# Three-layer compressed field-interaction network with a three-layer MLP head

A Trainium2 kernel in raw Bass, and a series of changes to it. Each change is traced through the code, then its result is given.

The batch is handled in 32 steps of 64 examples. Pool gathers embedding rows into `x_rows[:, s % 2]`, SP (and ACT for one half of step 1) stores them to `scratch`, and DMAs reload them as `q_tile` and the shifted tiles of `spread`. DVE and Pool form field products in `p_l0`, the ring `p_dve` and `p_pool`, PE contracts them with weights into `acc0`, `acc1` and `acc2`, and ACT evicts with ReLU to feed the next layer. Sums over the embedding dimension go to `z` and, every second step, through an MLP that also uses `acc0`. Every hand-over between engines is a semaphore count, such as `x_stored`, `q_loaded`, `l0_used`, `dve_made` and `pool_used`.

## The inputs

The reference program's inputs, by name, type and shape:

~~~text
dense_ctx: float32 [2048, 16]
ids: int32 [2048, 32]
tbl_0: float32 [1000, 16]
tbl_1: float32 [125000, 16]
tbl_2: float32 [12500, 16]
tbl_3: float32 [1000, 16]
tbl_4: float32 [1000, 16]
tbl_5: float32 [1250, 16]
tbl_6: float32 [125000, 16]
tbl_7: float32 [125000, 16]
tbl_8: float32 [12500, 16]
tbl_9: float32 [1000, 16]
tbl_10: float32 [125000, 16]
tbl_11: float32 [12500, 16]
tbl_12: float32 [1250, 16]
tbl_13: float32 [12500, 16]
tbl_14: float32 [1250, 16]
tbl_15: float32 [125000, 16]
tbl_16: float32 [1250, 16]
tbl_17: float32 [12500, 16]
tbl_18: float32 [1000, 16]
tbl_19: float32 [1250, 16]
tbl_20: float32 [1000, 16]
tbl_21: float32 [1000, 16]
tbl_22: float32 [12500, 16]
tbl_23: float32 [125000, 16]
tbl_24: float32 [12500, 16]
tbl_25: float32 [12500, 16]
tbl_26: float32 [125000, 16]
tbl_27: float32 [1000, 16]
tbl_28: float32 [12500, 16]
tbl_29: float32 [1250, 16]
tbl_30: float32 [1000, 16]
tbl_31: float32 [1250, 16]
W_top1: float32 [208, 512]
b_top1: float32 [512]
W_top2: float32 [512, 256]
b_top2: float32 [256]
W_top3: float32 [256, 1]
L0_rec_W0: float32 [32, 32, 64]
L0_rec_W1: float32 [32, 64, 64]
L0_rec_W2: float32 [32, 64, 64]
~~~

## The kernel

This version passes the check below.

~~~python
from contextlib import ExitStack
import concourse.bass as bass
from concourse import mybir
import numpy as np
ALU = mybir.AluOpType
ACT = mybir.ActivationFunctionType
AX_X = mybir.AxisListType.X
F32 = mybir.dt.float32
I32 = mybir.dt.int32
P = 128
FIELDS = 32
DIM = 16
K = 64
BATCH = 2048
Q = P // FIELDS
SB = 64
STEPS = BATCH // SB
COLS = SB * DIM
BLK = COLS // 2
XI = COLS // Q // DIM
TILES = BATCH // P
C0 = 5
CP = C0 - 1
CL = FIELDS * K // P
NT = CL // 2
NA = CP
POOL_CHUNK = NT - 1
CD = CL - 1
RING = 10
SP_QUADS, ACT_QUADS = (0, 1), (2, 3)
ALL_QUADS = 0, 2, 1, 3
H1, H2 = 512, 256
DENSE = 16
TOP = K + DENSE
GROUPS_L1 = [(0, 3), (3, 2), (5, 2), (8, 3), (11, 3), (14, 2)]
GROUPS_L2 = [(0, 2), (2, 3), (5, 2), (8, 3), (11, 1), (12, 2), (14, 2)]
GROUPS_LAST = [(0, 2), (2, 3), (5, 2), (8, 3), (11, 1), (12, 2), (14, 1), (15, 1)]
A_USED = CD - (NT - NA)
POOL_AFTER_L1, POOL_AFTER_L2 = 9, 11
POOL_AFTER_L1_OF_0, POOL_AFTER_L2_OF_0 = 4, 14
L0_AFTER = 3
L0_OF_1_AFTER = 10, 13
L0_OF_2_AFTER = 7
GATHERED_BEFORE, THEN = 44, 4
MLP1_AFTER, MLP2_AFTER, MLP3_AFTER = 5, 5, 13
BUSY_BETWEEN, BUSY_BEHIND = 2, 4
BUSY_AT_END = 2, 1
LATE_MLP1_AFTER, LATE_MLP2_AFTER, LATE_MLP3_AFTER = 4, 15, 6
def gathers_before(s):
    return min(GATHERED_BEFORE + XI * s, XI * STEPS)
def sums_by_act(s):
    return s % 2 == 1 and s >= 5
def stored(s):
    return 32 * (s + 2)
def l0_by_dve(s):
    return min(2 * CP * (s + 1), 5 * CP)
def l0_by_pool(s):
    return CP * (s - 1) - CP // 2
def of_block(x, b):
    return x.rearrange("p (h b n) -> p b h n", h=2, b=2)[:, b]
def halves(acc):
    return acc.rearrange("p (h n) -> p h n", h=2)
def dve_slot(c):
    return c if c < POOL_CHUNK else c - 1
def dve_from(s, layer):
    if layer == 1:
        return max(0, 2 * CD * s - CD)
    return min(2 * CD * (s + 1), 2 * CD * STEPS - CD)
def pool_from(s, layer):
    if layer == 1:
        return max(0, 2 * s - 1)
    return min(2 * s + 2, 2 * STEPS - 1)
def build_kernel(nc, ids, table, first_row, dense_t, w0_mh, w0_hm, w1, w2, w_top1, b_top1, w_top2,
                 b_top2, w_top3, scratch, y):
    with ExitStack() as ctx:
        def sb(name, shape, dt=F32):
            return ctx.enter_context(nc.sbuf_tensor(name, shape, dt))
        def psum(name, shape, dt=F32):
            return ctx.enter_context(nc.psum_tensor(name, shape, dt))
        def sem(name):
            return ctx.enter_context(nc.semaphore(name))
        ids_s = sb("ids_s", [P, STEPS * XI], I32)
        first_s = sb("first_s", [P, 1], I32)
        x_rows = sb("x_rows", [P, 2, XI * DIM])
        spread = sb("spread", [P, 3, NT, COLS])
        q_tile = sb("q_tile", [P, COLS])
        p_dve = sb("p_dve", [P, RING, COLS])
        p_pool = sb("p_pool", [P, COLS])
        x_s = sb("x_s", [P, 2, COLS])
        p_l0 = sb("p_l0", [P, C0, COLS])
        out_l = sb("out_l", [P, 3, BLK])
        z = sb("z", [P, 2, 3, 2, SB // 2])
        z_all = sb("z_all", [P, 2, P])
        h1 = sb("h1", [P, H1 // P, P])
        h2 = sb("h2", [P, H2 // P, P])
        y_row = sb("y_row", [1, P])
        w0_b = sb("w0_b", [P, CP, K])
        w0_s = sb("w0_s", [P, C0, K])
        w1_s = sb("w1_s", [P, CL, K])
        w2_s = sb("w2_s", [P, CL, K])
        wt1 = sb("wt1", [P, 2, H1])
        wt2 = sb("wt2", [P, H1 // P, H2])
        wt3 = sb("wt3", [P, H2 // P])
        bt1 = sb("bt1", [P, H1 // P])
        bt2 = sb("bt2", [P, H2 // P])
        acc0 = psum("acc0", [P, BLK])
        acc1 = [psum(f"acc1_{u}", [P, BLK]) for u in range(2)]
        acc2 = psum("acc2", [P, BLK])
        xa = psum("xa", [P, COLS])
        xb = psum("xb", [P, COLS])
        ids_loaded = sem("ids_loaded")
        ids_rest_loaded = sem("ids_rest_loaded")
        w_loaded = sem("w_loaded")
        ids_ready = sem("ids_ready")
        w0_ready = sem("w0_ready")
        gathered = [sem(f"gathered{u}") for u in range(2)]
        x_stored = sem("x_stored")
        half_stored_by_act = sem("half_stored_by_act")
        q_loaded = sem("q_loaded")
        half_gathered = [[sem(f"half{b}_of_step{s}_gathered") for b in range(2)] for s in range(2)]
        half_q_loaded = [[sem(f"half{b}_of_step{s}_q_loaded") for b in range(2)] for s in range(2)]
        half_a_loaded = [[sem(f"half{b}_of_step{s}_a_loaded") for b in range(2)] for s in range(2)]
        a_loaded = [sem(f"a_loaded{u}") for u in range(3)]
        b_loaded = [sem(f"b_loaded{u}") for u in range(3)]
        l0_made = sem("l0_made")
        l0_made_by_dve = sem("l0_made_by_dve")
        squares_made = sem("squares_made")
        l0_used = sem("l0_used")
        dve_made = sem("dve_made")
        dve_used = sem("dve_used")
        pool_made = sem("pool_made")
        pool_used = sem("pool_used")
        x1s_ready = sem("x1s_ready")
        x2s_ready = sem("x2s_ready")
        x1a_ready = sem("x1a_ready")
        x1b_ready = sem("x1b_ready")
        x2a_ready = sem("x2a_ready")
        x2b_ready = sem("x2b_ready")
        out_ready = [sem(f"out{n}_ready") for n in range(3)]
        z_made = [sem(f"z{n}_made") for n in range(3)]
        z_moved = sem("z_moved")
        dense_loaded = sem("dense_loaded")
        mlp_made = sem("mlp_made")
        mlp_done = sem("mlp_done")
        y_stored = sem("y_stored")
        CONSTS = [
            (w0_s[:, 0:CP, :], w0_mh[0:CP * P].rearrange("(c p) k -> p c k", p=P)),
            (w0_b[:], w0_hm.rearrange("(c p) k -> p c k", p=P)),
            (w0_s[0:FIELDS, CP, :], w0_mh[CP * P:]),
            (w1_s[:], w1.rearrange("(c p) k -> p c k", p=P)),
            (w2_s[:], w2.rearrange("(c p) k -> p c k", p=P)),
            (wt2[:], w_top2.rearrange("(c p) n -> p c n", p=P)),
            (wt3[:], w_top3), (bt1[:], b_top1), (bt2[:], b_top2),
            (wt1[:, 0, :], w_top1[0:P]), (wt1[0:TOP, 1, :], w_top1[P:]),
        ]
        LOADED = 16 * len(CONSTS)
        FIRST_IDS = 2 * XI
        block = ctx.enter_context(nc.Block())
        def store_half_by(engine, s, b, signal):
            engine.wait_ge(half_gathered[s][b], 16 * XI // 2)
            n = XI // 2 * DIM
            for first in 0, FIELDS:
                dst = scratch[s, first:first + FIELDS, b * BLK:(b + 1) * BLK].rearrange(
                    "m (j n) -> m j n", j=Q)
                engine.dma_start(dst, x_rows[:, s, b * n:(b + 1) * n]).then_inc(signal, 16)
        def load_tiles_by(engine, s, first_tile, n, quads, signal):
            for q in quads:
                o = Q * first_tile + q + 1
                first = scratch[s, o:o + 1, :]
                src = bass.AP(first.tensor, first.offset, [[COLS, FIELDS], [Q * COLS, n], [1, COLS]])
                engine.dma_start(spread[q * FIELDS:(q + 1) * FIELDS, s % 3, first_tile:first_tile + n, :],
                                 src).then_inc(signal, 16)
        def load_half_by(engine, s, b, quads):
            cols = slice(b * BLK, (b + 1) * BLK)
            for q in quads:
                engine.dma_start(q_tile[q * FIELDS:(q + 1) * FIELDS, cols],
                                 scratch[s, 0:FIELDS, cols]).then_inc(half_q_loaded[s][b], 16)
            for i, n, signal in ((0, NA, half_a_loaded[s][0]),) if b == 0 else \
                    ((0, NA // 2, half_a_loaded[s][1]), (NA // 2, NA - NA // 2, a_loaded[s])):
                for q in quads:
                    o = Q * i + q + 1
                    first = scratch[s, o:o + 1, cols]
                    src = bass.AP(first.tensor, first.offset, [[COLS, FIELDS], [Q * COLS, n], [1, BLK]])
                    engine.dma_start(spread[q * FIELDS:(q + 1) * FIELDS, s, i:i + n, cols],
                                     src).then_inc(signal, 16)
        @block.sync
        def _(sp):
            def store_x(s):
                sp.wait_ge(gathered[s % 2], 16 * XI * (s // 2))
                for first in 0, FIELDS:
                    dst = scratch[s, first:first + FIELDS, :].rearrange("m (j n) -> (m j) n", j=Q)
                    sp.dma_start(dst, x_rows[:, s % 2, :]).then_inc(x_stored, 16)
            def load_half(s, b, quads):
                load_half_by(sp, s, b, quads)
            def load_a(s):
                if s >= 3:
                    sp.wait_ge(dve_made, dve_from(s - 3, 2) + A_USED)
                sp.wait_ge(x_stored, stored(s))
                load_tiles_by(sp, s, 0, NA, ALL_QUADS, a_loaded[s % 3])
            def load_b(s, quads):
                if s >= 3:
                    sp.wait_ge(dve_made, dve_from(s - 3, 2) + CD)
                    sp.wait_ge(pool_made, pool_from(s - 3, 2) + 1)
                load_tiles_by(sp, s, NA, NT - NA, quads, b_loaded[s % 3])
            def q_is_free(s):
                if s >= 1:
                    sp.wait_ge(l0_made_by_dve, l0_by_dve(s - 1))
                    sp.wait_ge(squares_made, 2 * s)
                if s >= 3:
                    sp.wait_ge(l0_made, l0_by_pool(s - 1))
            def load_q(s):
                q_is_free(s)
                for q in ALL_QUADS:
                    sp.dma_start(q_tile[q * FIELDS:(q + 1) * FIELDS, :],
                                 scratch[s, 0:FIELDS, :]).then_inc(q_loaded, 16)
            sp.dma_start(ids_s[:, 0:FIRST_IDS], ids[:, 0:FIRST_IDS]).then_inc(ids_loaded, 16)
            sp.dma_start(first_s[:], first_row).then_inc(ids_loaded, 16)
            sp.dma_start(ids_s[:, FIRST_IDS:], ids[:, FIRST_IDS:]).then_inc(ids_rest_loaded, 16)
            for dst, src in CONSTS:
                sp.dma_start(dst, src).then_inc(w_loaded, 16)
            for b in range(2):
                store_half_by(sp, 0, b, x_stored)
                sp.wait_ge(x_stored, 32 * (b + 1))
                load_half(0, b, SP_QUADS)
            load_b(0, SP_QUADS)
            store_half_by(sp, 1, 0, x_stored)
            sp.wait_ge(x_stored, 96)
            q_is_free(1)
            load_half(1, 0, ALL_QUADS)
            sp.wait_ge(half_stored_by_act, 32)
            load_half(1, 1, SP_QUADS)
            load_b(1, SP_QUADS)
            store_x(2)
            sp.wait_ge(x_stored, stored(2))
            load_q(2)
            load_a(2)
            for s in range(2, STEPS):
                load_b(s, ALL_QUADS)
                if s + 1 < STEPS:
                    store_x(s + 1)
                    load_a(s + 1)
                    load_q(s + 1)
        @block.gpsimd
        def _(pool):
            def gather(n):
                s, i = divmod(n, XI)
                if n == 0:
                    pool.wait_ge(ids_ready, 1)
                if n == FIRST_IDS:
                    pool.wait_ge(ids_ready, 2)
                if i == 0 and s >= 2:
                    pool.wait_ge(x_stored, stored(s - 2))
                if i == 0 and s == 3:
                    pool.wait_ge(half_stored_by_act, 32)
                nc.gpsimd.indirect_dma_start(
                    out=x_rows[:, s % 2, i * DIM:(i + 1) * DIM], out_offset=None, in_=table,
                    in_offset=bass.IndirectOffsetOnAxis(ap=ids_s[:, n:n + 1], axis=0),
                ).then_inc(half_gathered[s][i * 2 // XI] if s < 2 else gathered[s % 2], 16)
            def first_layer_products(s):
                pool.wait_ge(q_loaded, 16 * Q * (s - 1))
                pool.wait_ge(a_loaded[s % 3], 16 * Q * (s // 3 + 1))
                pool.wait_ge(l0_used, 2 * s)
                q = q_tile[:].rearrange("p (o n) -> p o n", o=1).broadcast_to([P, 2, COLS])
                for c in (0, 2) if s > 2 else (2,):
                    nc.gpsimd.tensor_tensor(p_l0[:, c:c + 2, :], spread[:, s % 3, c:c + 2, :],
                                            q, ALU.mult).then_inc(l0_made, 2)
            def product(s, layer):
                n = pool_from(s, layer)
                pool.wait_ge(x1s_ready if layer == 1 else x2s_ready, s + 1)
                if layer == 1:
                    pool.wait_ge(b_loaded[s % 3], 16 * Q * (s // 3 + 1))
                if n > 0:
                    pool.wait_ge(pool_used, n)
                nc.gpsimd.tensor_tensor(p_pool[:], spread[:, s % 3, POOL_CHUNK, :], x_s[:, layer - 1, :],
                                        ALU.mult).then_inc(pool_made, 1)
            def gathers(first, end):
                for n in range(min(first, XI * STEPS), min(end, XI * STEPS)):
                    gather(n)
            gathers(0, 3 * XI)
            product(0, 1)
            gathers(3 * XI, 3 * XI + THEN)
            product(1, 1)
            gathers(3 * XI + THEN, gathers_before(1))
            for s in range(1, STEPS):
                n = gathers_before(s)
                if s + 1 < STEPS:
                    first_layer_products(s + 1)
                if s > 1:
                    gathers(n, n + THEN)
                product(s - 1, 2)
                gathers(n + THEN if s > 1 else n, n + 2 * THEN if s > 1 else n + THEN)
                if s + 1 < STEPS:
                    product(s + 1, 1)
                gathers(n + 2 * THEN if s > 1 else n + THEN, n + XI)
            product(STEPS - 1, 2)
        @block.scalar
        def _(act):
            def relu_a(acc, signal):
                for b in range(2):
                    for to in 0, K:
                        last = nc.scalar.activation(of_block(xa[to:to + K, :], b),
                                                    halves(acc[b * K:(b + 1) * K, :]), ACT.Relu)
                last.then_inc(signal, 1)
            def relu_b(acc, signal):
                for b in range(2):
                    lo, hi = acc[b * K:b * K + FIELDS, :], acc[b * K + FIELDS:(b + 1) * K, :]
                    for q in range(Q):
                        last = nc.scalar.activation(of_block(xb[q * FIELDS:(q + 1) * FIELDS, :], b),
                                                    halves(hi if q % 2 == 0 else lo), ACT.Relu)
                last.then_inc(signal, 1)
            def relu_s(acc, layer, signal):
                for b in range(2):
                    for to in 0, K:
                        last = nc.scalar.activation(of_block(x_s[to:to + K, layer - 1, :], b),
                                                    halves(acc[b * K:(b + 1) * K, :]), ACT.Relu)
                last.then_inc(signal, 1)
            def squares(s):
                act.wait_ge(q_loaded, 16 * Q * (s - 1))
                act.wait_ge(l0_used, 2 * s)
                nc.scalar.activation(p_l0[0:FIELDS, CP, :], q_tile[0:FIELDS, :],
                                     ACT.Square).then_inc(squares_made, 2)
            def half_squares(s, b):
                act.wait_ge(half_q_loaded[s][b], 16 * Q)
                if s > 0:
                    act.wait_ge(l0_used, 2 * s)
                cols = slice(b * BLK, (b + 1) * BLK)
                nc.scalar.activation(p_l0[0:FIELDS, CP, cols], q_tile[0:FIELDS, cols],
                                     ACT.Square).then_inc(squares_made, 1)
            def x1_a(s):
                if s == 1:
                    act.wait_ge(dve_made, POOL_CHUNK)
                if s >= 2:
                    act.wait_ge(dve_made, dve_from(s - 2, 2) + POOL_CHUNK)
                act.wait_ge(l0_used, 2 * (s + 1))
                relu_a(acc0, x1a_ready)
            def x1_s(s):
                if s > 0:
                    act.wait_ge(pool_made, pool_from(s - 1, 1) + 1)
                relu_s(acc0, 1, x1s_ready)
            def out_0(s):
                if s > 0:
                    act.wait_ge(z_made[0], s)
                nc.scalar.activation(out_l[:, 0, :], acc0[:], ACT.Relu).then_inc(out_ready[0], 1)
            def sums_0(s, part):
                act.wait_ge(out_ready[0], s + 1)
                for i in range(part * SB // 4, (part + 1) * SB // 4):
                    cols = out_l[:, 0, i * DIM:(i + 1) * DIM]
                    last = nc.scalar.activation(cols, cols, ACT.Relu,
                                                accum_out=z[:, s // 2 % 2, 0, 1, i:i + 1])
                if part == 1:
                    last.then_inc(z_made[0], 1)
            def x1_b(s):
                if s == 1:
                    act.wait_ge(dve_made, CD)
                if s >= 2:
                    act.wait_ge(dve_made, dve_from(s - 2, 2) + CD)
                relu_b(acc0, x1b_ready)
            def x2_a(s):
                act.wait_ge(dve_used, dve_from(s, 1) + CD)
                if s == 0:
                    act.wait_ge(pool_used, 1)
                if s + 1 < STEPS:
                    act.wait_ge(dve_made, dve_from(s + 1, 1) + POOL_CHUNK)
                else:
                    act.wait_ge(dve_made, dve_from(s - 1, 2) + POOL_CHUNK)
                relu_a(acc1[s % 2], x2a_ready)
            def x2_b(s):
                if s + 1 < STEPS:
                    act.wait_ge(dve_made, dve_from(s + 1, 1) + CD)
                else:
                    act.wait_ge(dve_made, dve_from(s - 1, 2) + CD)
                relu_b(acc1[s % 2], x2b_ready)
            def x2_s(s):
                if s > 0:
                    act.wait_ge(pool_made, pool_from(s - 1, 2) + 1)
                relu_s(acc1[s % 2], 2, x2s_ready)
            def out_1(s):
                if s > 0:
                    act.wait_ge(z_made[1], s)
                nc.scalar.activation(out_l[:, 1, :], acc1[s % 2][:], ACT.Relu).then_inc(out_ready[1], 1)
            def out_2(s):
                act.wait_ge(dve_used, dve_from(s, 2) + CD)
                if s > 0:
                    act.wait_ge(z_made[2], s)
                nc.scalar.activation(out_l[:, 2, :], acc2[:], ACT.Relu).then_inc(out_ready[2], 1)
            def move_sums(t, to, k, n):
                to_cols = z_all[to:to + K, k, :].rearrange("p (u h b i) -> p b u h i", u=2, h=2, b=2)
                for b in range(2):
                    last = nc.scalar.activation(
                        to_cols[:, b], z[b * K:(b + 1) * K, t % 2, n].rearrange("p u (h i) -> p u h i", h=2),
                        ACT.Copy)
                return last
            def move_z01(t):
                act.wait_ge(z_made[0], 2 * (t + 1))
                move_sums(t, 0, 0, 0)
                act.wait_ge(z_made[1], 2 * (t + 1))
                move_sums(t, K, 0, 1)
            def move_z2(t):
                act.wait_ge(z_made[2], 2 * (t + 1))
                move_sums(t, 0, 1, 2).then_inc(z_moved, 1)
            def load_dense(t):
                act.dma_start(z_all[K:TOP, 1, :], dense_t[:, t * P:(t + 1) * P]).then_inc(dense_loaded, 16)
            def mlp1(t):
                act.wait_ge(mlp_made, 3 * t + 1)
                for n in range(H1 // P):
                    last = nc.scalar.activation(h1[:, n, :], acc0[:, n * P:(n + 1) * P], ACT.Relu,
                                                bias=bt1[:, n:n + 1])
                last.then_inc(mlp_done, 1)
                if t + 1 < TILES:
                    load_dense(t + 1)
            def mlp2(t):
                act.wait_ge(mlp_made, 3 * t + 2)
                for n in range(H2 // P):
                    last = nc.scalar.activation(h2[:, n, :], acc0[:, n * P:(n + 1) * P], ACT.Relu,
                                                bias=bt2[:, n:n + 1])
                last.then_inc(mlp_done, 1)
            def mlp3(t):
                act.wait_ge(mlp_made, 3 * t + 3)
                if t > 0:
                    act.wait_ge(y_stored, 16 * t)
                nc.scalar.activation(y_row[:], acc0[0:1, 0:P], ACT.Copy).then_inc(mlp_done, 1)
                act.wait_ge(mlp_done, 3 * t + 3)
                act.dma_start(y[:, t * P:(t + 1) * P], y_row[:]).then_inc(y_stored, 16)
            load_dense(0)
            for b in range(2):
                act.wait_ge(x_stored, 32 * (b + 1))
                load_half_by(act, 0, b, ACT_QUADS)
                if b == 1:
                    load_tiles_by(act, 0, NA, NT - NA, ACT_QUADS, b_loaded[0])
                half_squares(0, b)
            act.wait_ge(w_loaded, LOADED)
            x1_a(0)
            x1_s(0)
            out_0(0)
            for s in range(STEPS):
                t = s // 2 - 2
                even = s % 2 == 0
                x1_b(s)
                if s >= 2:
                    out_2(s - 2)
                if s >= 1:
                    x2_a(s - 1)
                if sums_by_act(s):
                    sums_0(s, 0)
                if s == 0:
                    store_half_by(act, 1, 1, half_stored_by_act)
                    half_squares(1, 0)
                    act.wait_ge(half_stored_by_act, 32)
                    load_half_by(act, 1, 1, ACT_QUADS)
                    load_tiles_by(act, 1, NA, NT - NA, ACT_QUADS, b_loaded[1])
                    half_squares(1, 1)
                if s > 1 and s + 1 < STEPS:
                    squares(s + 1)
                if t >= 0 and even:
                    mlp1(t)
                if t >= 0 and not even:
                    mlp2(t)
                if sums_by_act(s):
                    sums_0(s, 1)
                if s == STEPS - 1:
                    move_z01(TILES - 2)
                    move_z2(TILES - 2)
                if s >= 1:
                    x2_b(s - 1)
                if s == 1:
                    squares(2)
                if t >= 0 and not even:
                    mlp3(t)
                if s >= 1:
                    x2_s(s - 1)
                    out_1(s - 1)
                if s % 2 == 1 and 3 <= s < STEPS - 1:
                    move_z01(s // 2 - 1)
                    move_z2(s // 2 - 1)
                if s + 1 < STEPS:
                    x1_a(s + 1)
                    x1_s(s + 1)
                    out_0(s + 1)
            x2_a(STEPS - 1)
            mlp1(TILES - 2)
            out_2(STEPS - 2)
            x2_b(STEPS - 1)
            mlp2(TILES - 2)
            x2_s(STEPS - 1)
            out_1(STEPS - 1)
            mlp3(TILES - 2)
            move_z01(TILES - 1)
            out_2(STEPS - 1)
            move_z2(TILES - 1)
            mlp1(TILES - 1)
            mlp2(TILES - 1)
            mlp3(TILES - 1)
            act.wait_ge(y_stored, 16 * TILES)
        @block.vector
        def _(dve):
            def over(x, n):
                return x.rearrange("p (o n) -> p o n", o=1).broadcast_to([P, n, x.shape[1]])
            def products(s, layer, c, n):
                i = dve_from(s, layer) + dve_slot(c)
                if i + n > RING:
                    dve.wait_ge(dve_used, i + n - RING)
                to, tile = i % RING, c % NT
                x = xa if c < NT else xb
                nc.vector.tensor_tensor(p_dve[:, to:to + n, :], spread[:, s % 3, tile:tile + n, :],
                                        over(x[:], n), ALU.mult).then_inc(dve_made, n)
            def layer1(s, c, n):
                if c == 0:
                    dve.wait_ge(x1a_ready, s + 1)
                    dve.wait_ge(a_loaded[s % 3], 16 * Q * (s // 3 + 1))
                if c <= NA < c + n:
                    dve.wait_ge(b_loaded[s % 3], 16 * Q * (s // 3 + 1))
                if c == NT:
                    dve.wait_ge(x1b_ready, s + 1)
                products(s, 1, c, n)
            def layer2(s, c, n):
                if c == 0:
                    dve.wait_ge(x2a_ready, s + 1)
                if c == NT:
                    dve.wait_ge(x2b_ready, s + 1)
                products(s, 2, c, n)
            def sums(s, n):
                if s % 2 == 0 and s >= 4:
                    dve.wait_ge(z_moved, s // 2 - 1)
                dve.wait_ge(out_ready[n], s + 1)
                nc.vector.reduce_sum(z[:, s // 2 % 2, n, s % 2, :],
                                     out_l[:, n, :].rearrange("p (i d) -> p i d", d=DIM),
                                     AX_X).then_inc(z_made[n], 1)
            def first_layer_half(s, b, first, n):
                dve.wait_ge(half_q_loaded[s][b], 16 * Q)
                if b == 0:
                    dve.wait_ge(half_a_loaded[s][0], 16 * Q)
                elif first == 0:
                    dve.wait_ge(half_a_loaded[s][1], 16 * Q)
                else:
                    dve.wait_ge(a_loaded[s], 16 * Q)
                if s > 0:
                    dve.wait_ge(l0_used, 2 * s)
                cols = slice(b * BLK, (b + 1) * BLK)
                nc.vector.tensor_tensor(p_l0[:, first:first + n, cols], spread[:, s, first:first + n, cols],
                                        over(q_tile[:, cols], n), ALU.mult).then_inc(l0_made_by_dve, n)
            def first_layer_of_2():
                dve.wait_ge(q_loaded, 16 * Q)
                dve.wait_ge(a_loaded[2], 16 * Q)
                dve.wait_ge(l0_used, 4)
                n = CP // 2
                nc.vector.tensor_tensor(p_l0[:, 0:n, :], spread[:, 2, 0:n, :],
                                        over(q_tile[:], n), ALU.mult).then_inc(l0_made_by_dve, 2 * n)
            dve.wait_ge(ids_loaded, 32)
            nc.vector.tensor_tensor(ids_s[:, 0:FIRST_IDS], ids_s[:, 0:FIRST_IDS],
                                    first_s[:].broadcast_to([P, FIRST_IDS]), ALU.add).then_inc(ids_ready, 1)
            dve.wait_ge(ids_rest_loaded, 16)
            nc.vector.tensor_tensor(ids_s[:, FIRST_IDS:], ids_s[:, FIRST_IDS:],
                                    first_s[:].broadcast_to([P, STEPS * XI - FIRST_IDS]),
                                    ALU.add).then_inc(ids_ready, 1)
            dve.wait_ge(w_loaded, LOADED)
            for part in (w0_s[:, 0:CP - 1, :], w0_b[:, 0:CP - 1, :]), \
                    (w0_s[0:K, CP - 1, :], w0_b[0:K, CP - 1, :]), \
                    (w0_s[K:P - FIELDS, CP - 1, :], w0_b[K:P - FIELDS, CP - 1, :]):
                nc.vector.tensor_tensor(part[0], part[0], part[1], ALU.add).then_inc(w0_ready, 1)
            first_layer_half(0, 0, 0, CP)
            first_layer_half(0, 1, 0, CP // 2)
            first_layer_half(0, 1, CP // 2, CP // 2)
            for s in range(STEPS):
                for c, n in GROUPS_L1:
                    if c == NT:
                        if not sums_by_act(s):
                            sums(s, 0)
                        if s >= 2:
                            sums(s - 2, 1)
                    if s == 0 and c == L0_OF_1_AFTER[0] + 1:
                        first_layer_half(1, 0, 0, CP)
                    if s == 0 and c == L0_OF_1_AFTER[1] + 1:
                        first_layer_half(1, 1, 0, CP // 2)
                        first_layer_half(1, 1, CP // 2, CP // 2)
                    layer1(s, c, n)
                if s >= 2:
                    sums(s - 2, 2)
                if s >= 1:
                    for c, n in GROUPS_L2:
                        if s == 1 and c == L0_OF_2_AFTER + 1:
                            first_layer_of_2()
                        layer2(s - 1, c, n)
            for c, n in GROUPS_LAST:
                if c == NT:
                    sums(STEPS - 2, 1)
                    sums(STEPS - 2, 2)
                if c == CL - 2:
                    sums(STEPS - 1, 1)
                layer2(STEPS - 1, c, n)
            sums(STEPS - 1, 2)
        @block.tensor
        def _(pe):
            def contract(acc, w, prod, start, stop):
                for b in range(2):
                    last = nc.tensor.matmul(halves(acc[b * K:(b + 1) * K, :]), w, of_block(prod, b),
                                            start=start, stop=stop)
                return last
            def layer0(s, mlp_evictions):
                if mlp_evictions > 0:
                    pe.wait_ge(mlp_done, mlp_evictions)
                pe.wait_ge(x1b_ready, s)
                pe.wait_ge(out_ready[0], s)
                for c in CP, *range(CP):
                    rows = P if c < CP else FIELDS
                    if c == CP:
                        pe.wait_ge(squares_made, 2 * (s + 1))
                    elif s == 2 and c < CP // 2:
                        pe.wait_ge(l0_made_by_dve, l0_by_dve(2))
                    else:
                        pe.wait_ge(l0_made, l0_by_pool(s) - CP + c + 1)
                    last = contract(acc0, w0_s[0:rows, c, :], p_l0[0:rows, c, :], c == CP, c == CP - 1)
                last.then_inc(l0_used, 2)
            def layer0_half(s, h):
                if s > 0 and h == 0:
                    pe.wait_ge(x1b_ready, s)
                    pe.wait_ge(out_ready[0], s)
                for c in CP, *range(CP):
                    rows = P if c < CP else FIELDS
                    if c == CP:
                        pe.wait_ge(squares_made, 2 * s + h + 1)
                    else:
                        pe.wait_ge(l0_made_by_dve, 2 * CP * s + CP * h + c + 1)
                    for b in range(2):
                        last = nc.tensor.matmul(halves(acc0[b * K:(b + 1) * K, :])[:, h], w0_s[0:rows, c, :],
                                                of_block(p_l0[0:rows, c, :], b)[:, h],
                                                start=c == CP, stop=c == CP - 1)
                last.then_inc(l0_used, 1)
            def keep_busy(acc, n):
                for _ in range(n):
                    nc.tensor.matmul(acc[0:K, :], w1_s[:, 0, :],
                                     wt2[:, 0:BLK // H2, :].rearrange("p k n -> p (k n)"), start=True, stop=True)
            def pool_chunk(s, stop):
                pe.wait_ge(pool_made, pool_from(s, 1) + 1)
                contract(acc1[s % 2], w1_s[:, POOL_CHUNK, :], p_pool[:], False, stop
                         ).then_inc(pool_used, 1)
            def layer1(s, c):
                if c == 0 and s >= 2:
                    pe.wait_ge(out_ready[1], s - 1)
                if c != POOL_CHUNK:
                    i = dve_from(s, 1) + dve_slot(c)
                    pe.wait_ge(dve_made, i + 1)
                    contract(acc1[s % 2], w1_s[:, c, :], p_dve[:, i % RING, :], c == 0,
                             c == CL - 1 and s > 0).then_inc(dve_used, 1)
                if s == 1 and c == POOL_AFTER_L1_OF_0:
                    pool_chunk(0, True)
                if s > 0 and c == POOL_AFTER_L1:
                    pool_chunk(s, False)
            def layer2(s, c):
                if c == 0 and s > 0:
                    pe.wait_ge(out_ready[2], s)
                if c != POOL_CHUNK:
                    i = dve_from(s, 2) + dve_slot(c)
                    pe.wait_ge(dve_made, i + 1)
                    contract(acc2, w2_s[:, c, :], p_dve[:, i % RING, :], c == 0, c == CL - 1
                             ).then_inc(dve_used, 1)
                if c == (POOL_AFTER_L2 if s > 0 else POOL_AFTER_L2_OF_0):
                    pe.wait_ge(pool_made, pool_from(s, 2) + 1)
                    contract(acc2, w2_s[:, POOL_CHUNK, :], p_pool[:], False, False
                             ).then_inc(pool_used, 1)
            def mlp1(t):
                pe.wait_ge(z_moved, t + 1)
                pe.wait_ge(dense_loaded, 16 * (t + 1))
                pe.wait_ge(x1b_ready, min(2 * t + 5, STEPS))
                pe.wait_ge(out_ready[0], min(2 * t + 5, STEPS))
                if t > 0:
                    pe.wait_ge(mlp_done, 3 * t)
                for n in range(H1 // P):
                    cols = slice(n * P, (n + 1) * P)
                    nc.tensor.matmul(acc0[:, cols], wt1[:, 0, cols], z_all[:, 0, :],
                                     start=True, stop=False)
                    last = nc.tensor.matmul(acc0[:, cols], wt1[0:TOP, 1, cols], z_all[0:TOP, 1, :],
                                            start=False, stop=True)
                last.then_inc(mlp_made, 1)
            def mlp2(t):
                pe.wait_ge(mlp_done, 3 * t + 1)
                pe.wait_ge(x1b_ready, min(2 * t + 6, STEPS))
                pe.wait_ge(out_ready[0], min(2 * t + 6, STEPS))
                for n in range(H2 // P):
                    cols = slice(n * P, (n + 1) * P)
                    for k in range(H1 // P):
                        last = nc.tensor.matmul(acc0[:, cols], wt2[:, k, cols], h1[:, k, :],
                                                start=(k == 0), stop=(k == H1 // P - 1))
                last.then_inc(mlp_made, 1)
            def mlp3(t):
                pe.wait_ge(mlp_done, 3 * t + 2)
                for k in range(H2 // P):
                    last = nc.tensor.matmul(acc0[0:1, 0:P], wt3[:, k:k + 1], h2[:, k, :],
                                            start=(k == 0), stop=(k == H2 // P - 1))
                last.then_inc(mlp_made, 1)
            pe.wait_ge(w_loaded, LOADED)
            pe.wait_ge(w0_ready, 3)
            layer0_half(0, 0)
            keep_busy(acc2, BUSY_BETWEEN)
            layer0_half(0, 1)
            keep_busy(acc2, BUSY_BEHIND)
            for s in range(STEPS):
                t = s // 2 - 2
                even = s % 2 == 0
                for c in range(CL):
                    layer1(s, c)
                    if t >= 0 and even and c == MLP1_AFTER:
                        mlp1(t)
                    if t >= 0 and not even and c == MLP2_AFTER:
                        mlp2(t)
                    if t >= 0 and not even and c == MLP3_AFTER:
                        mlp3(t)
                    if s == 0 and c in L0_OF_1_AFTER:
                        layer0_half(1, L0_OF_1_AFTER.index(c))
                if s > 0:
                    for c in range(CL):
                        layer2(s - 1, c)
                        if c == (L0_AFTER if s > 1 else L0_OF_2_AFTER) and s + 1 < STEPS:
                            layer0(s + 1, 3 * t + (1 if even else 3))
                        if s + 1 == STEPS and c == LATE_MLP1_AFTER:
                            mlp1(TILES - 2)
                        if s + 1 == STEPS and c == LATE_MLP2_AFTER:
                            mlp2(TILES - 2)
            for c in range(CL):
                layer2(STEPS - 1, c)
                if c == LATE_MLP3_AFTER:
                    mlp3(TILES - 2)
            pe.wait_ge(out_ready[1], STEPS)
            keep_busy(acc1[0], BUSY_AT_END[0])
            mlp1(TILES - 1)
            keep_busy(acc1[0], BUSY_AT_END[1])
            mlp2(TILES - 1)
            mlp3(TILES - 1)
def pairs():
    delta, m = np.divmod(np.arange(CP * P), FIELDS)
    m = np.concatenate([m, np.arange(FIELDS)])
    return m, (m + np.concatenate([delta + 1, np.zeros(FIELDS, int)])) % FIELDS
def layer_rows():
    c, p = np.divmod(np.arange(CL * P), P)
    m = (p % FIELDS + Q * (c % NT) + p // FIELDS + 1) % FIELDS
    h = (p + FIELDS * (c // NT)) % K
    return m * K + h
def kernel(**inputs):
    import concourse.bacc as bacc
    from concourse.bass_utils import run_bass_kernel_spmd
    raw = {k: np.asarray(v) for k, v in inputs.items()}
    m, h = pairs()
    w0 = raw["L0_rec_W0"]
    tables = [raw[f"tbl_{f}"] for f in range(FIELDS)]
    starts = np.cumsum([0] + [len(t) for t in tables[:-1]]).astype(np.int32)
    ids = raw["ids"].reshape(STEPS, Q, XI, FIELDS).transpose(3, 1, 0, 2).reshape(P, STEPS, XI)
    ids_of_halves = raw["ids"][:2 * SB].reshape(2, 2, Q, XI // 2, FIELDS).transpose(4, 2, 0, 1, 3)
    arrays = dict(
        ids=np.concatenate([ids_of_halves.reshape(P, 2, XI), ids[:, 2:]], axis=1).reshape(P, STEPS * XI),
        table=np.concatenate(tables), first_row=np.repeat(starts, Q)[:, None],
        dense_t=raw["dense_ctx"].T, w0_mh=w0[m, h], w0_hm=w0[h, m][:CP * P],
        w1=raw["L0_rec_W1"].reshape(FIELDS * K, K)[layer_rows()],
        w2=raw["L0_rec_W2"].reshape(FIELDS * K, K)[layer_rows()],
        w_top1=raw["W_top1"], b_top1=raw["b_top1"].reshape(H1 // P, P).T,
        w_top2=raw["W_top2"], b_top2=raw["b_top2"].reshape(H2 // P, P).T,
        w_top3=raw["W_top3"].reshape(H2 // P, P).T,
    )
    arrays = {f"in_{k}": np.ascontiguousarray(v) for k, v in arrays.items()}
    nc = bacc.Bacc("TRN2", target_bir_lowering=False, num_devices=1)
    aps = {k[3:]: nc.dram_tensor(k, v.shape, mybir.dt.from_np(v.dtype), kind="ExternalInput").ap()
           for k, v in arrays.items()}
    y = nc.dram_tensor("y", (1, BATCH), F32, kind="ExternalOutput").ap()
    scratch = nc.dram_tensor("x0_of_steps", (STEPS, 2 * FIELDS, COLS), F32, kind="Internal").ap()
    build_kernel(nc, scratch=scratch, y=y, **aps)
    result = run_bass_kernel_spmd(nc, [arrays], core_ids=[0])
    return result.results[0]["y"].reshape(BATCH, 1)
~~~

## The check

Each version is built for the chip and then run in the instruction-level simulator with its race detector on. The run must end, and the outputs must be finite and agree with the reference within bounds. A version can fail by a data race (a PSUM bank conflict among them), a semaphore race, a deadlock, NaN or inf, wrong values, a read of memory that it has not written, or a refusal by the build. The simulator fills memory that was never written with NaN and refuses most reads of bytes that still belong to an earlier tile.

## Change 1, to the kernel above

~~~diff
--- before.py
+++ after.py
@@ -249,9 +249,7 @@
                 if n == FIRST_IDS:
                     pool.wait_ge(ids_ready, 2)
                 if i == 0 and s >= 2:
-                    pool.wait_ge(x_stored, stored(s - 2))
-                if i == 0 and s == 3:
-                    pool.wait_ge(half_stored_by_act, 32)
+                    pool.wait_ge(x_stored, stored(s - 2) if s >= 4 else 64 * (s - 1))
                 nc.gpsimd.indirect_dma_start(
                     out=x_rows[:, s % 2, i * DIM:(i + 1) * DIM], out_offset=None, in_=table,
                     in_offset=bass.IndirectOffsetOnAxis(ap=ids_s[:, n:n + 1], axis=0),
~~~

The first gather of steps 2 and 3 now waits on x_stored for 64 and 128, and the Pool wait on half_stored_by_act is removed. Two things are to be checked: whether x_stored at 128 proves that ACT's store has finished reading its half of x_rows slot 1, and whether SP can complete store_x(2) without any gather of step 3.

Only SP's stores increment `x_stored`: 64 for step 0, 32 for `store_half_by(sp, 1, 0, x_stored)`, 32 for `store_x(2)`. `store_x(3)` stands behind `sp.wait_ge(x_stored, stored(2))`, which is 128, so 128 can be reached only with both DMAs of `store_x(2)` complete. SP issues `store_x(2)` after `sp.wait_ge(half_stored_by_act, 32)`, and 32 means that both DMAs of ACT's half store have finished. A gather released at 128 therefore comes after both reads of slot 1. For step 2 the new value is 64 * 1 = 64, equal to `stored(0)`.

`store_x(2)` waits for `gathered[0]` at 16 * 16 * 1 = 256, the gathers numbered 32 to 47. `gathers(0, 3 * XI)` issues all of them, and step 3 begins at 48. SP's waits ahead of it, after step 0's stores, are `half_gathered[1][0]` 128, `x_stored` 96, `l0_made_by_dve` 8, `squares_made` 2 and `half_stored_by_act` 32. They need the constants, step-0 work and step-1 gathers only, and ACT reaches its store after `x1_b(0)`, which waits for no Pool product. Pool can stand at gather 48 while 128 arrives.

Verdict: it passes the check.

Result: the version passed the check.

## Change 2, on top of change 1

~~~diff
--- before.py
+++ after.py
@@ -51,7 +51,7 @@
 def sums_by_act(s):
     return s % 2 == 1 and s >= 5
 def stored(s):
-    return 32 * (s + 2)
+    return 32 * (s + 3)
 def l0_by_dve(s):
     return min(2 * CP * (s + 1), 5 * CP)
 def l0_by_pool(s):
@@ -115,7 +115,6 @@
         w0_ready = sem("w0_ready")
         gathered = [sem(f"gathered{u}") for u in range(2)]
         x_stored = sem("x_stored")
-        half_stored_by_act = sem("half_stored_by_act")
         q_loaded = sem("q_loaded")
         half_gathered = [[sem(f"half{b}_of_step{s}_gathered") for b in range(2)] for s in range(2)]
         half_q_loaded = [[sem(f"half{b}_of_step{s}_q_loaded") for b in range(2)] for s in range(2)]
@@ -156,13 +155,13 @@
         LOADED = 16 * len(CONSTS)
         FIRST_IDS = 2 * XI
         block = ctx.enter_context(nc.Block())
-        def store_half_by(engine, s, b, signal):
+        def store_half_by(engine, s, b):
             engine.wait_ge(half_gathered[s][b], 16 * XI // 2)
             n = XI // 2 * DIM
             for first in 0, FIELDS:
                 dst = scratch[s, first:first + FIELDS, b * BLK:(b + 1) * BLK].rearrange(
                     "m (j n) -> m j n", j=Q)
-                engine.dma_start(dst, x_rows[:, s, b * n:(b + 1) * n]).then_inc(signal, 16)
+                engine.dma_start(dst, x_rows[:, s, b * n:(b + 1) * n]).then_inc(x_stored, 16)
         def load_tiles_by(engine, s, first_tile, n, quads, signal):
             for q in quads:
                 o = Q * first_tile + q + 1
@@ -219,15 +218,15 @@
             for dst, src in CONSTS:
                 sp.dma_start(dst, src).then_inc(w_loaded, 16)
             for b in range(2):
-                store_half_by(sp, 0, b, x_stored)
+                store_half_by(sp, 0, b)
                 sp.wait_ge(x_stored, 32 * (b + 1))
                 load_half(0, b, SP_QUADS)
             load_b(0, SP_QUADS)
-            store_half_by(sp, 1, 0, x_stored)
+            store_half_by(sp, 1, 0)
             sp.wait_ge(x_stored, 96)
             q_is_free(1)
             load_half(1, 0, ALL_QUADS)
-            sp.wait_ge(half_stored_by_act, 32)
+            sp.wait_ge(x_stored, 128)
             load_half(1, 1, SP_QUADS)
             load_b(1, SP_QUADS)
             store_x(2)
@@ -299,6 +298,12 @@
                         last = nc.scalar.activation(of_block(xa[to:to + K, :], b),
                                                     halves(acc[b * K:(b + 1) * K, :]), ACT.Relu)
                 last.then_inc(signal, 1)
+            def half_relu_a(acc, h):
+                for b in range(2):
+                    for to in 0, K:
+                        last = nc.scalar.activation(of_block(xa[to:to + K, :], b)[:, h],
+                                                    halves(acc[b * K:(b + 1) * K, :])[:, h], ACT.Relu)
+                return last
             def relu_b(acc, signal):
                 for b in range(2):
                     lo, hi = acc[b * K:b * K + FIELDS, :], acc[b * K + FIELDS:(b + 1) * K, :]
@@ -329,8 +334,14 @@
                     act.wait_ge(dve_made, POOL_CHUNK)
                 if s >= 2:
                     act.wait_ge(dve_made, dve_from(s - 2, 2) + POOL_CHUNK)
-                act.wait_ge(l0_used, 2 * (s + 1))
-                relu_a(acc0, x1a_ready)
+                if s < 2:
+                    for h in range(2):
+                        act.wait_ge(l0_used, 2 * s + h + 1)
+                        last = half_relu_a(acc0, h)
+                    last.then_inc(x1a_ready, 1)
+                else:
+                    act.wait_ge(l0_used, 2 * (s + 1))
+                    relu_a(acc0, x1a_ready)
             def x1_s(s):
                 if s > 0:
                     act.wait_ge(pool_made, pool_from(s - 1, 1) + 1)
@@ -441,9 +452,9 @@
                 if sums_by_act(s):
                     sums_0(s, 0)
                 if s == 0:
-                    store_half_by(act, 1, 1, half_stored_by_act)
+                    store_half_by(act, 1, 1)
                     half_squares(1, 0)
-                    act.wait_ge(half_stored_by_act, 32)
+                    act.wait_ge(x_stored, 128)
                     load_half_by(act, 1, 1, ACT_QUADS)
                     load_tiles_by(act, 1, NA, NT - NA, ACT_QUADS, b_loaded[1])
                     half_squares(1, 1)
~~~

ACT's half store of step 1 now counts on x_stored, stored(s) rises by 32, and x1_a for steps 0 and 1 evicts acc0 in two halves. Two things are to be checked: whether x_stored at 96 proves that SP's half of step 1 is in scratch, and whether half_relu_a can read half 0 of acc0 safely beside layer0_half(s, 1).

`x_stored` stands at 64 after step 0; SP's `store_half_by(sp, 1, 0)` and ACT's `store_half_by(act, 1, 1)` then add 32 each. ACT's store waits for step-0 counts, `w_loaded` and `half_gathered[1][1]`, nothing behind SP's `sp.wait_ge(x_stored, 96)`. ACT's 32 can complete 96 with SP's half still in flight, which is a semaphore fault. It is met second: ACT reaches that store only after `x1_a(0)`, whose second half needs `l0_used` at 2, so `layer0_half(0, 1)` has already run.

`acc0` holds 512 fp32 columns per partition, 2048 bytes, one bank. `half_relu_a(acc0, 0)` starts at `l0_used` 1 and reads columns 0 to 255, first on partitions 0-63. PE meanwhile passes `keep_busy(acc2, BUSY_BETWEEN)` and enters `layer0_half(0, 1)`. Its first matmul waits for `squares_made` at 2, which ACT's Square raised ahead of this eviction, and writes columns 256 to 511 on partitions 0-63. No wait puts it behind the ReLU. The Trainium skill's PSUM page says two engines on one bank and quadrant collide even at disjoint columns. Read and write race.

Verdict: it fails with a data race.

Result: the version failed with a data race.

~~~text
PsumBankConflict: PSUM bank conflict (core 0): PE WRITE(acc0) and the earlier Activation READ(acc0) both use PSUM bank 0, partitions 0-31, and nothing orders them: the earlier instruction is Activation instruction #17 and engine PE is only synchronized with Activation instructions through #15. Two engines may not access one 2048-byte PSUM bank within the same 32-partition quadrant at the same time, reads included and whether or not their bytes overlap (here partitions 0-63 on Activation and 0-63 on PE): the bank is one single-ported RAM per partition and the hardware does not arbitrate. On trn2 the NEFF runs to completion and NRT reports TRAINIUM_NC_ERROR_TYPE_PSUM_COLLISION (NRT_EXEC_COMPLETED_WITH_ERR, code 1004), a colliding read can return corrupted data and a colliding Activation or DVE write is mostly dropped; measured for every pairing of a PE write, an Activation read or write and a DVE read or write in one block, clean across quadrants and across banks. Order the two with a semaphore wait, or put them on different banks. (neuron-cc's scheduler fences such pairs, in a pass concourse does not run; Tile serializes the accesses to each PSUM bank.)
[cut]
~~~

## Change 3, to the kernel above

~~~diff
--- before.py
+++ after.py
@@ -51,7 +51,7 @@
 def sums_by_act(s):
     return s % 2 == 1 and s >= 5
 def stored(s):
-    return 32 * (s + 2)
+    return 32 * (s + 3)
 def l0_by_dve(s):
     return min(2 * CP * (s + 1), 5 * CP)
 def l0_by_pool(s):
~~~

The threshold that stored(s) returns rises by 32 for every step, while the stores and the semaphores they increment stay as they were. Two things are to be checked: whether the stores issued by then bring x_stored to stored(2) where SP waits after store_x(2), and whether the gathers of steps 2 and 3 can meet stored(s - 2) before their own stores are needed.

Before SP's `sp.wait_ge(x_stored, stored(2))`, `x_stored` receives 64 from step 0, 32 from `store_half_by(sp, 1, 0, x_stored)` and 32 from `store_x(2)`. ACT's half of step 1 counts on `half_stored_by_act` instead. The sum is 128, while `stored(2)` is now 32 * 5 = 160. The next 32 come from `store_x(3)`, which SP issues in its loop at s = 2, after `load_q(2)`, `load_a(2)` and `load_b(2)`. All of these stand behind the wait on SP's own queue, so SP waits for itself.

The first gather of step 2 asks for `stored(0)` = 96, which SP's half store of step 1 gives from step-1 gathers alone. The first gather of step 3 asks for `stored(1)` = 128, which `store_x(2)` gives from gathers 32 to 47. Both pass, but they add nothing to `x_stored`.

With `load_q(2)` never issued, `q_loaded` stays at 0. Pool parks in `first_layer_products(2)`, ACT in `squares(2)` and DVE in `first_layer_of_2`, each asking for 64. The machine stops.

Verdict: it deadlocks.

Result: the version deadlocked.

~~~text
DeadlockException: Deadlock detected!
simulate(): machine quiescent with 40 timeline(s) still parked — deadlock:
  Core 0: SP waits for an instruction of its own.
  Core 0: SP is stuck at I-114 (EventSemaphore, just before kernel.py:214): x_stored (Sem107) is 128 and must be >= 160. SP I-129 (DMACopy, kernel.py:192) would add 16, but comes 13 instructions after this wait, on the same engine; 57 more instructions would add to i
~~~

## Change 4, to the kernel above

~~~diff
--- before.py
+++ after.py
@@ -37,10 +37,11 @@
 GROUPS_LAST = [(0, 2), (2, 3), (5, 2), (8, 3), (11, 1), (12, 2), (14, 1), (15, 1)]
 A_USED = CD - (NT - NA)
 POOL_AFTER_L1, POOL_AFTER_L2 = 9, 11
-POOL_AFTER_L1_OF_0, POOL_AFTER_L2_OF_0 = 4, 14
+POOL_AFTER_L1_OF_0, POOL_AFTER_L2_OF_0 = 1, 14
 L0_AFTER = 3
 L0_OF_1_AFTER = 10, 13
 L0_OF_2_AFTER = 7
+DVE_L0_OF_2_BEFORE = 2
 GATHERED_BEFORE, THEN = 44, 4
 MLP1_AFTER, MLP2_AFTER, MLP3_AFTER = 5, 5, 13
 BUSY_BETWEEN, BUSY_BEHIND = 2, 4
@@ -260,6 +261,8 @@
                 pool.wait_ge(q_loaded, 16 * Q * (s - 1))
                 pool.wait_ge(a_loaded[s % 3], 16 * Q * (s // 3 + 1))
                 pool.wait_ge(l0_used, 2 * s)
+                if s == 2:
+                    pool.wait_ge(l0_made_by_dve, l0_by_dve(2))
                 q = q_tile[:].rearrange("p (o n) -> p o n", o=1).broadcast_to([P, 2, COLS])
                 for c in (0, 2) if s > 2 else (2,):
                     nc.gpsimd.tensor_tensor(p_l0[:, c:c + 2, :], spread[:, s % 3, c:c + 2, :],
@@ -280,7 +283,7 @@
             product(0, 1)
             gathers(3 * XI, 3 * XI + THEN)
             product(1, 1)
-            gathers(3 * XI + THEN, gathers_before(1))
+            gathers(3 * XI + THEN, gathers_before(1) + THEN)
             for s in range(1, STEPS):
                 n = gathers_before(s)
                 if s + 1 < STEPS:
@@ -288,10 +291,10 @@
                 if s > 1:
                     gathers(n, n + THEN)
                 product(s - 1, 2)
-                gathers(n + THEN if s > 1 else n, n + 2 * THEN if s > 1 else n + THEN)
+                gathers(n + THEN, n + 2 * THEN if s > 1 else n + 3 * THEN)
                 if s + 1 < STEPS:
                     product(s + 1, 1)
-                gathers(n + 2 * THEN if s > 1 else n + THEN, n + XI)
+                gathers(n + 2 * THEN if s > 1 else n + 3 * THEN, n + XI)
             product(STEPS - 1, 2)
         @block.scalar
         def _(act):
~~~

Pool's step-2 first_layer_products gains a wait on l0_made_by_dve, some early gathers move forward, pool_chunk(0, True) follows chunk 1, and an unused constant is added. Two things are to be checked: whether DVE can bring l0_made_by_dve to 20 without work that Pool issues after that wait, and whether the new ranges issue every gather once, with its x_rows slot free.

`l0_made_by_dve` is 16 after steps 0 and 1, and `first_layer_of_2` adds 2 * 2, giving 20. DVE runs it before chunk 8 of layer 2 of step 0; the group before it needs `dve_used` at 35 + 2 - 10 = 27. PE reaches that in layer 1 of step 1, past `pool_chunk(1, False)`, which needs `pool_made` 2. `product(1, 1)` makes it 2 and stands ahead of the new wait. Its `pool_used` 1, which `x2_a(0)` also needs, comes from `pool_chunk(0, True)` after chunk 1, at `dve_made` 17 and `pool_made` 1. `q_loaded` 64 and `a_loaded[2]` 64 rest on gathers up to 47, and `l0_used` 4 on PE's step 0. Nothing behind the wait is needed.

The ranges are 0-47, 48-51 and 52-63. In the loop at s = 1, n = 60 gives 64-71 and 72-75, and s = 2 starts at 76 with 76-79, 80-83 and 84-91, so each number occurs once. Gathers 60-63 follow step 3's waits at 48. Gather 64 waits for `stored(2)` = 128, so `store_x(2)` has read slot 0.

Verdict: it passes the check.

Result: the version passed the check.

## Change 5, on top of change 4

~~~diff
--- before.py
+++ after.py
@@ -261,8 +261,6 @@
                 pool.wait_ge(q_loaded, 16 * Q * (s - 1))
                 pool.wait_ge(a_loaded[s % 3], 16 * Q * (s // 3 + 1))
                 pool.wait_ge(l0_used, 2 * s)
-                if s == 2:
-                    pool.wait_ge(l0_made_by_dve, l0_by_dve(2))
                 q = q_tile[:].rearrange("p (o n) -> p o n", o=1).broadcast_to([P, 2, COLS])
                 for c in (0, 2) if s > 2 else (2,):
                     nc.gpsimd.tensor_tensor(p_l0[:, c:c + 2, :], spread[:, s % 3, c:c + 2, :],
@@ -580,7 +578,7 @@
                     sums(s - 2, 2)
                 if s >= 1:
                     for c, n in GROUPS_L2:
-                        if s == 1 and c == L0_OF_2_AFTER + 1:
+                        if s == 1 and c == DVE_L0_OF_2_BEFORE:
                             first_layer_of_2()
                         layer2(s - 1, c, n)
             for c, n in GROUPS_LAST:
~~~

Pool's step-2 wait on l0_made_by_dve is removed, and DVE runs first_layer_of_2 before chunk 2 of layer 2 of step 0 instead of chunk 8. Two things are to be checked: whether Pool's and DVE's step-2 accesses to p_l0 and q_tile stay ordered against every conflicting access, and whether q_loaded, a_loaded[2] and l0_used can reach their values without DVE's later products.

For step 2 DVE writes `p_l0[:, 0:2, :]`, Pool writes `p_l0[:, 2:4, :]` and ACT's `squares(2)` writes chunk 4, so the writers are disjoint. Each waits for `l0_used` at 4, after PE's last read in `layer0_half(1, 1)`. In `layer0(2)` PE waits for `squares_made` 6, for `l0_made_by_dve` 20 at chunks 0 and 1, and for `l0_made` 1 and 2 at chunks 2 and 3. Pool's step-3 write needs `l0_used` 6. All three only read `q_tile`, and `q_is_free(3)` asks for `l0_made_by_dve` 20, `squares_made` 6 and `l0_made` 2 before the next load. Pool's removed wait guarded none of these accesses.

`GROUPS_L2` holds `(2, 3)`, so the call runs once, after chunks 0 and 1. `q_loaded` 64 comes from `load_q(2)`, which needs `x_stored` 128, `l0_made_by_dve` 16 and `squares_made` 4. The 16 is complete within DVE's step 0, and gathers 32 to 47 precede Pool's first product. `load_a(2)` has no `dve_made` wait, since s < 3. `l0_used` 4 comes from PE after chunks 10 and 13 of step 0. No product from chunk 2 onward is needed.

Verdict: it passes the check.

Result: the version passed the check.
